# A change to a kernel

A Trainium2 kernel in raw Bass. Each change is traced through the code before it is run; then its result is given, and at the end why.

## The inputs

From the reference program:

~~~python
kernel_name = 'mk_vit_tower_d1_tok_img256_r4_731083'
~~~

The reference program's inputs, by name, type and shape:

~~~text
x: float32 [64, 1, 224, 224]
L0_tok_weight: float32 [1600, 64]
L0_tok_bias: float32 [64]
L0_attn_w_qkv: float32 [192, 64]
L0_attn_b_qkv: float32 [192]
L0_attn_w_proj: float32 [64, 64]
L0_attn_b_proj: float32 [64]
L0_attn_scale: float32 []
L0_attn_riem_scale: float32 []
L0_attn_grassman_scale: float32 []
L0_attn_bn_gamma: float32 [24]
L0_attn_bn_beta: float32 [24]
L0_attn_bn_mean: float32 [24]
L0_attn_bn_var: float32 [24]
L0_attn_conv_w: float32 [8, 24]
L0_attn_conv_b: float32 [8]
L0_ffn_router_w1: float32 [64, 32]
L0_ffn_router_b1: float32 [32]
L0_ffn_router_w2: float32 [32, 6]
L0_ffn_router_b2: float32 [6]
L0_ffn_expert_w1: float32 [6, 64, 64]
L0_ffn_expert_b1: float32 [6, 64]
L0_ffn_expert_w2: float32 [6, 64, 64]
L0_ffn_expert_b2: float32 [6, 64]
L0_ffn_expert_w3: float32 [6, 64, 64]
L0_ffn_expert_b3: float32 [6, 64]
~~~

## The kernel

This version passes the check below. Parts that the changes do not touch are left out, as marked.

~~~python
from contextlib import ExitStack
import concourse.bass as bass
from concourse import mybir
B, IMG = 64, 224
PH, PW, SH, SW = 64, 25, 64, 12
NH = (IMG - PH) // SH + 1
NW = (IMG - PW) // SW + 1
N = NH * NW
C, H = 64, 8
D = C // H
E, RH = 6, 32
EPS = 1e-5
PAIRS = B // 2
COLS = PAIRS * N
GROUPS = 4
GP = PAIRS // GROUPS
GN = GP * N
# ... lines 18 to 21 left out
QM = (QB + 1) * NI
XW = SW * (NW - 1) + PW
SP = GP // 2
SN = SP * N
STEPS = 2 * GROUPS
STRIPS = SP * NH
PER = NW + 2
RAWS, ROWS = 3, 2
XG = STRIPS * PER * SW
HS = STRIPS // 2
EN = HS * NW
# ... lines 33 to 39 stand in the diff
TT = 2 * N
T2 = PAIRS // 2
BP = PAIRS // 2
BT = T2 // 2
EW = 2 * E
ROUTE_LOGITS = 3
ROUTE_TOP = ROUTE_LOGITS + 3 + 3 * (E - 1) + 2
ROUTE_ALL = ROUTE_TOP + 9
def _columns():
    at, where = 0, {}
    for name, n in [("tok", TOK), ("vec", 32),
                    ("ident", 128), ("eye64", 64), ("center", 128), ("avg", 128), ("headmask", H), ("eye8", D * D),
                    ("wq", 128), ("wk", 128), ("wv_a", C), ("wv_b", C),
                    ("conv", 3 * HI), ("wproj", 128), ("wr1", 2 * RH), ("wr2", 2 * E), ("b3", 128), ("erow", EW),
                    ("w1", 3 * 128), ("w2", 3 * 128), ("w3", 3 * C)]:
# ... lines 55 to 62 left out
def vit_tower_kernel(nc, x, wpack, out):
# ... lines 64 to 69 left out
    with ExitStack() as ctx:
# ... lines 71 to 73 left out
        bank = [PS[:, 512 * i:512 * (i + 1)] for i in range(8)]
# ... lines 75 to 81 left out
        def tap(u, r):
            a = (0 if u % 2 == r else TOK) + (u // 2) * C
            return taps[64 * r:64 * r + 64, a:a + C]
# ... lines 85 to 92 left out
        KBD = sb("kbd", [128, PAIRS * 2 * N])
        VBD = sb("vbd", [128, PAIRS * H * 2 * (D + 1)])
        xc = sb("centered", [128, 2 * GN])
        sq = sb("square", [128, 2 * GN])
        var_eps = sb("var_eps", [TT, 2 * GROUPS * 8])
        rstd = sb("rstd", [TT, 2 * GROUPS * 8])
        minus_half = sb("minus_half", [128, 8])
        tokens_qk = sb("tokens_qk", [128, 2 * 4 * 128])
        grams_0 = sb("grams_0", [128, 8 * C + D * 32])
# ... lines 102 to 109 left out
        w3s = sb("w3_swapped", [128, 3 * C])
        b2s = sb("b2_swapped", [128, 3])
        wt = sb("weights_t", [2 * EW, 2 * GN], f32r)
        erows = sb("erows", [2 * EW, EW * C], f32r)
        kbd = KBD[:, :].rearrange("p (a k n) -> p a k n", a=PAIRS, k=2)
        vbd = VBD[:, :].rearrange("p (a h g d) -> p a h g d", a=PAIRS, h=H, g=2)
# ... lines 116 to 126 left out
        gmask = [grams_0[:, u * 4 * C:(u + 1) * 4 * C] for u in range(2)]
        cgram = grams_0[:, 8 * C:8 * C + D * 32]
# ... lines 129 to 141 left out
        osb = part(0, T2 * 2 * C)
# ... lines 143 to 152 left out
        NR = 2 * E * BT
        rt = [part(1, NR) for _ in range(7)]
        r1 = [part(1, 2 * BT) for _ in range(4)]
        outt = [part(1, GN) for _ in range(2)]
        S = {n: ctx.enter_context(nc.semaphore(n)) for n in """
            w_embed w_rest w_late pix0 pix1 pix2 pix3 pix4 pix5 pix6 pix7 taps_done sort_v sort_a raw_pads embed gelu_done prep prep_pow
            half_s xc_done sq_done cen_mm var_mm eps_s pow_s bc_mm xn_done
            zero_vbd zero_bdm pads
            q_mm k_mm q_done k_done kbd_k tok_tr v_mm qk_tok_done v_tok_done
            gram_mm gmask_done cgram_done atop_cp atop_mm g_mm aug_done elim pivots qr_pow lu linv_done sel_mm
            mstep z_mm ik_cp sel_cp z_cp bd_done kp_mm kp_done cvec_mm cvec
# ... lines 164 to 181 left out
        def to_phases(eng, copy, e, lo, hi, done):
# ... lines 183 to 185 left out
            if g >= ROWS:
                eng.wait_ge(S["embed"], g - ROWS + 1)
            src = raw(e).rearrange("p (s c u) -> p u s c", s=2, u=SW)
            copy(phases(g)[:, lo:hi, :, k, :], src[:, lo:hi]).then_inc(S[done], 1)
        def norm_parts(buf, g, tag=""):
            a = (GROUPS * (tag == "2") + g) * 8
            return buf[:, a:a + 8]
        @block.sync
        def _(sp):
            early = COL["wproj"][0]
            sp.dma_start(taps[:, 0:TOK], wpack[:, 0:TOK]).then_inc(S["w_embed"], 16)
            for e in range(STEPS):
# ... lines 198 to 201 left out
                for s in range(2):
                    b0 = s * PAIRS + e * SP
# ... lines 204 to 208 left out
                if e == 3:
                    sp.dma_start(W[:, 0:early - TOK], wpack[:, TOK:early]).then_inc(S["w_rest"], 16)
            sp.dma_start(W[:, early - TOK:], wpack[:, early:NCOLS]).then_inc(S["w_late"], 16)
            for g in range(GROUPS):
                sp.wait_ge(S["tiles_out"], g + 1)
                tiles = osb[0:TT, g * 4 * 2 * C:(g + 1) * 4 * 2 * C].rearrange("p (t h c) -> p h t c", h=2, c=C)
# ... lines 215 to 218 left out
            sp.wait_ge(S["stored"], 16 * 2 * GROUPS)
        @block.gpsimd
        def _(pool):
# ... lines 222 to 251 left out
            def keys(b):
                for g in (2 * b, 2 * b + 1):
                    pool.wait_ge(S["k_done"], g + 1)
                    pool.tensor_copy(kbd[:, g * GP:(g + 1) * GP, 0, :],
                                     k_sb[:, gcols(g)].rearrange("p (a n) -> p a n", n=N)).then_inc(S["kbd_k"], 1)
            def block_queries(s, u, wait):
                if wait:
                    pool.wait_ge(S["dots"], s - 1)
                qv = q_sb[:, ds(s * N, QB * NI)].rearrange("p (c i) -> p c i", i=NI)
                pool.tensor_tensor(qbd[u][:, :].rearrange("p (c h i) -> p c h i", c=QB, h=H),
                                   qv.unsqueeze(2).to_broadcast([128, QB, H, NI]),
                                   w("headmask").unsqueeze(1).unsqueeze(3).to_broadcast([128, QB, H, NI]),
                                   ALU.mult).then_inc(S["qbd_ready"], 1)
            def second_products():
                pool.wait_ge(S["sel_cp"], 1)
                pool.wait_ge(S["z_mm"], 1)
# ... lines 268 to 283 left out
            def second_blocks():
# ... lines 285 to 288 left out
                for g in range(2):
                    for half in range(2):
                        r = slice(64 * half, 64 * half + 64)
                        dst = bdm[r, g * GP * 128:(g + 1) * GP * 128].rearrange("p (a c) -> p a c", c=128)
                        pool.tensor_tensor(dst[:, :, 64 * half:64 * half + 64].rearrange("p a (h c) -> p a h c", c=D),
                                           z[r, g * GP:(g + 1) * GP, :].unsqueeze(2).to_broadcast([64, GP, H, D]),
                                           w("headmask")[r].unsqueeze(1).unsqueeze(3).to_broadcast([64, GP, H, D]),
                                           ALU.mult).then_inc(S["bd_done"], 1)
            inverse_std(0)
            inverse_std(1)
            first_eight(0)
            pool.wait_ge(S["atop_cp"], 2)
            keys(0)
            pool.wait_ge(S["kbd_k"], 2)
            pool.wait_ge(S["sort_v"], SHARED_STEPS)
            pool.wait_ge(S["sort_a"], ALL_SORTS)
# ... lines 305 to 319 stand in the diff
                    for k in range(2):
                        for i in range(2):
                            pool.tensor_copy(er_[:, i, :, k, :],
                                             we[:, i, :, k if i == 0 else 1 - k].unsqueeze(2).to_broadcast([2 * EW, 3, C]))\
                                .then_inc(S["erows_done"], 1)
                    pool.wait_ge(S["erows_done"], 4)
                elif s == 12:
                    second_products()
                elif s == 14:
                    second_blocks()
                    pool.wait_ge(S["bd_done"], 8)
                elif s == 25:
# ... lines 332 to 335 left out
        def steady(step, lo, hi):
            for s in range(lo, hi):
                step(s, s % 2, True)
        @block.scalar
        def _(act):
            def squares_ln(g):
# ... lines 342 to 344 left out
                nc.scalar.activation(slot(sq, g), bank[2][:, 0:GN], ACT.Square).then_inc(S["sq_done"], 1)
# ... lines 346 to 350 left out
            def center(g):
                if g >= 2:
                    act.wait_ge(S["xn_done"], g - 1)
                nc.scalar.activation(slot(xc, g), bank[2][:, 0:GN], ACT.Copy).then_inc(S["xc_done"], 1)
# ... lines 355 to 362 left out
            def gelu(g):
                act.wait_ge(S["w_rest"], 16)
                act.wait_ge(S["embed"], g + 1)
                for r in range(2):
                    src = embed_bank(g, r)[:, 0:2 * EN].rearrange("p (e a j) -> p e a j", e=2, j=NW)
                    dst = h_sb[:, gcols(g)].rearrange("p (e a i j) -> p e a i j", e=2, a=SP, i=NH)
                    nc.scalar.activation(dst[:, :, :, r, :], src[:, :, 0:SP, :], ACT.Gelu,
                                         bias=vec("tok_bias")).then_inc(S["gelu_done"], 1)
                    nc.scalar.activation(dst[:, :, 2 * r:2 * r + 2, 2, :], src[:, :, SP:HS, :], ACT.Gelu,
                                         bias=vec("tok_bias")).then_inc(S["gelu_done"], 1)
            def queries(g):
                act.wait_ge(S["q_mm"], g + 1)
                nc.scalar.activation(q_sb[:, gcols(g)], bank[4][:, 0:GN], ACT.Identity,
                                     bias=vec("bq")).then_inc(S["q_done"], 1)
            def keys(g):
                act.wait_ge(S["k_mm"], g + 1)
                nc.scalar.activation(k_sb[:, gcols(g)], bank[5][:, 0:GN], ACT.Identity,
                                     bias=vec("bk")).then_inc(S["k_done"], 1)
            def value_tokens(g):
                act.wait_ge(S["zero_vbd"], 3)
                act.wait_ge(S["v_mm"], g + 1)
# ... lines 384 to 390 stand in the diff
                if t >= 2:
                    act.wait_ge(S["gram_mm"], t - 1)
                nc.scalar.activation(qk_tok[t % 2], bank[4 + t % 2][0:64 + N, :], ACT.Copy).then_inc(S["qk_tok_done"], 1)
            def grass_keys(b):
                for g in (2 * b, 2 * b + 1):
                    act.wait_ge(S["kp_mm"], g + 1)
                    nc.scalar.activation(kbd[:, g * GP:(g + 1) * GP, 1, :],
                                         bank[KEY_BANKS[b][g % 2]][:, 0:GN].rearrange("p (a n) -> p a n", n=N),
                                         ACT.Copy).then_inc(S["kp_done"], 1)
            act.wait_ge(S["w_embed"], 16)
            nc.scalar.activation(taps[0:64, TOK:2 * TOK], taps[64:128, 0:TOK], ACT.Copy).then_inc(S["taps_done"], 1)
# ... lines 402 to 407 left out
            sort(5)
            gelu(1)
            queries(0)
            squares_ln(1)
            center(1)
            qk_tokens(0)
            qk_tokens(1)
            sort(6)
            queries(1)
            sort(7, 0)
            qk_tokens(2)
# ... lines 419 to 427 stand in the diff
            gelu(3)
            queries(2)
            keys(2)
            squares_ln(3)
# ... lines 432 to 442 stand in the diff
                act.wait_ge(S["dots"], s + 1)
                src = bank_pair(0, 128, 8 * N)
                e = er[u][:, 0:8 * N].rearrange("p (g c n) -> p g c n", g=2, n=N)
                r = er[u][:, 8 * N:24 * N].rearrange("p (g c) -> p g c", g=2)
                nc.scalar.activation(e, src.rearrange("p g (c k n) -> p g c k n", k=2, n=N)[:, :, :, 0, :],
                                     ACT.Copy).then_inc(S["sq3"], 1)
                nc.scalar.activation(r, src, ACT.Square).then_inc(S["sq3"], 1)
            def exponentials(s, u, wait):
                act.wait_ge(S["sub_s"], s + 1)
                if wait:
                    act.wait_ge(S["tr_s"], s - 1)
# ... lines 454 to 463 left out
            def heads_out(s):
                act.wait_ge(S["ot_s"], s + 1)
                if s + 1 < PAIRS:
# ... lines 467 to 469 left out
            def step(s, u, steady=False):
                if steady or 3 <= s < PAIRS + 3:
                    keys_out(s - 3, 1 - u, steady or s >= 5)
                if steady or 2 <= s < PAIRS + 2:
                    exponentials(s - 2, u, steady or s >= 4)
                if steady or s >= 5:
                    heads_out(s - 5)
                if steady or s < PAIRS:
                    squares(s, u, steady or s >= 2)
# ... lines 479 to 517 left out
                if g >= 2:
                    act.wait_ge(S["third"], 3 * (g - 1))
                lo, hi = slice(0, 64), slice(64, 128)
                a, b = h2[2 * (g % 2)], h2[2 * (g % 2) + 1]
                cols = slice(j * GN, (j + 1) * GN)
                nc.scalar.activation(a[lo, cols], bank[2][lo, 0:GN], ACT.Relu, bias=vec(f"b2_{j}")[lo]).then_inc(S["h2a_done"], 1)
                nc.scalar.activation(a[hi, cols], bank[3][hi, 0:GN], ACT.Relu, bias=vec(f"b2_{j}")[hi]).then_inc(S["h2a_done"], 1)
                if m < SHARED:
                    nc.scalar.activation(b[hi, cols], bank[2][hi, 0:GN], ACT.Relu, bias=b2s[hi, j:j + 1]).then_inc(S["h2b_act"], 1)
            def tiles_out(g):
                act.wait_ge(S["out_tr"], g + 1)
                nc.scalar.activation(osb[0:TT, g * 8 * C:(g + 1) * 8 * C], output_bank(g)[0:TT, 0:8 * C],
# ... lines 530 to 538 stand in the diff
            nc.scalar.activation(iqk, bank[6][:, 0:256], ACT.Copy).then_inc(S["sel_cp"], 1)
            steady(step, 11, 13)
            act.wait_ge(S["z_mm"], 2)
            nc.scalar.activation(zcols, bank[7][:, 0:D * BP], ACT.Copy).then_inc(S["z_cp"], 1)
            steady(step, 13, 15)
            grass_keys(1)
            steady(step, 15, 18)
            swap_halves()
            steady(step, 18, 20)
            for s in range(20, PAIRS + 5):
                step(s, s % 2)
                if s == 21:
                    squares_ln2(0)
                    squares_ln2(1)
                elif s == 26:
                    router_hidden(0)
                elif s == 27:
                    router_logits(0)
                elif s == 28:
                    router_exp(0, 0)
                elif s == 30:
                    router_exp(0, 1)
                elif s == 32:
                    weights_out(0)
                elif s == PAIRS + 2:
                    hidden_first(0)
                elif s == PAIRS + 3:
# ... lines 566 to 597 left out
        def _(dve):
# ... lines 599 to 610 left out
            def variance_eps(g, var_bank, tag=""):
                dve.wait_ge(S[f"var{tag}_mm"], g + 1)
                nc.vector.tensor_scalar(norm_parts(var_eps, g, tag), bank[var_bank][0:TT, 500:508], EPS, None,
                                        ALU.add).then_inc(S[f"eps{tag}_s"], 1)
            def scale_ln(g):
                dve.wait_ge(S["bc_mm"], g + 1)
                dve.wait_ge(S["xc_done"], g + 1)
                nc.vector.tensor_tensor(n_sb[:, gcols(g)], slot(xc, g), bank[3][:, 0:GN], ALU.mult).then_inc(S["xn_done"], 1)
# ... lines 619 to 626 left out
            def gram_blocks(t):
                dve.wait_ge(S["gram_mm"], t // 2 + 1)
                if t >= 2:
                    dve.wait_ge(S["cgram_done"], t - 1)
                if t == BT:
                    dve.wait_ge(S["g_mm"], 1)
                gm = gmask[t % 2].rearrange("p (a h d) -> p a h d", a=4, h=H)
                nc.vector.tensor_tensor(gm, bank[GRAM_BANKS[t % 2]][:, 0:4 * C].rearrange("p (a h d) -> p a h d", a=4, d=D),
                                        w("headmask").unsqueeze(1).unsqueeze(3).to_broadcast([128, 4, H, D]),
                                        ALU.mult).then_inc(S["gmask_done"], 1)
                dve.wait_ge(S["gmask_done"], t + 1)
                nc.vector.tensor_reduce(cgram.rearrange("p (d a) -> p a d", d=D)[:, 4 * (t % BT):4 * (t % BT) + 4, :],
                                        gm.rearrange("p a h d -> p a d h"), AX, ALU.add).then_inc(S["cgram_done"], 1)
# ... lines 640 to 647 left out
            def qr_load(b):
                if b == 0:
                    dve.wait_ge(S["w_rest"], 16)
# ... lines 651 to 700 left out
                                        sg.rearrange("p (h d) -> p h d", h=4).unsqueeze(3).to_broadcast([128, 4, D, D]),
                                        ALU.mult).then_inc(S["linv_done"], 1)
            def q_times_k(b):
                dve.wait_ge(S["sel_mm"], b + 1)
                J = D // 2
                link(nc.vector.tensor_copy(ik, bank[SELECT_BANK[b]][:, 128:256]), "ik_cp")
                iqv = bank[SELECT_BANK[b]][:, 0:128].rearrange("p (h j c) -> p h j c", h=4, j=J)
                ikv = ik.rearrange("p (h j c) -> p h j c", h=4, j=J)
                for j in range(J):
                    nc.vector.tensor_tensor(prods[:, j * 256:(j + 1) * 256].rearrange("p (h c a) -> p h c a", h=4, c=D),
                                            iqv[:, :, j, :].unsqueeze(3).to_broadcast([128, 4, D, D]),
# ... lines 712 to 728 stand in the diff
                        nc.vector.tensor_tensor(dst[:, :, 64 * half:64 * half + 64].rearrange("p a (h c) -> p a h c", c=D),
                                                z[r, g * GP:(g + 1) * GP, :].unsqueeze(2).to_broadcast([64, GP, H, D]),
                                                w("headmask")[r].unsqueeze(1).unsqueeze(3).to_broadcast([64, GP, H, D]),
                                                ALU.mult).then_inc(S["bd_done"], 1)
            dve.wait_ge(S["w_embed"], 16)
            nc.vector.tensor_copy(taps[64:128, TOK:2 * TOK], taps[0:64, 0:TOK]).then_inc(S["taps_done"], 1)
            for e in range(4):
                sort(e)
            dve.wait_ge(S["w_rest"], 16)
            link(nc.vector.tensor_scalar(mixc[0:HI, 0:3], vec("var_0", HI, 3), EPS, None, ALU.add), "prep")
            dve.wait_ge(S["prep_pow"], 1)
# ... lines 740 to 749 left out
            variance_eps(0, 3)
# ... lines 751 to 753 left out
            scale_ln(0)
            sort(5)
            keys(0)
            variance_eps(1, 3)
            gram_blocks(0)
            gram_blocks(1)
            scale_ln(1)
            keys(1)
            gram_blocks(2)
            gram_blocks(3)
            sort(6)
            for t in range(4, BT):
                gram_blocks(t)
            qr_load(0)
            for j in range(D - 1):
                eliminate(j)
            qr_scale(0)
            signs(0)
            for j in range(1, D):
                signs(j)
                if j == 1:
                    variance_eps(2, 3)
# ... lines 776 to 789 stand in the diff
                if wait:
                    dve.wait_ge(S["exp_s"], s - 1)
                a = bank_pair(2, 128, 4 * N).rearrange("p r (a n) -> p r a n", n=N)
                nc.vector.reduce_max(rmax[u].rearrange("p (r a) -> p r a", r=2), a, AX).then_inc(S["rmax_s"], 1)
                dve.wait_ge(S["rmax_s"], s + 1)
                nc.vector.tensor_scalar(rmaxc[u], rmax[u], cvec, None, ALU.add).then_inc(S["rmaxc_s"], 1)
                dve.wait_ge(S["rmaxc_s"], s + 1)
                nc.vector.scalar_tensor_tensor(tb[u].rearrange("p (r a n) -> p r a n", r=2, n=N), a, cvec,
                                               rmaxc[u].rearrange("p (r a) -> p r a", r=2).unsqueeze(3)
                                               .to_broadcast([128, 2, 4, N]),
                                               ALU.add, ALU.subtract).then_inc(S["sub_s"], 1)
# ... lines 801 to 813 left out
            def step(s, u, steady=False, between=None):
                if between is not None:
                    between()
                if steady or 1 <= s < PAIRS + 1:
                    row_max(s - 1, 1 - u, steady or s >= 3)
                if steady or 3 <= s < PAIRS + 3:
                    normalise(s - 3, 1 - u, steady or s >= 4)
# ... lines 821 to 836 left out
            def bc(a):
                return a[0:TT, :].unsqueeze(2).to_broadcast([TT, 2 * BT, E])
# ... lines 839 to 867 left out
            def route_weights(b):
# ... lines 869 to 874 left out
                dst = whl[0:TT, b * BT * 2 * EW:(b + 1) * BT * 2 * EW].rearrange("p (t k e) -> p t k e", k=2, e=EW)
# ... lines 876 to 893 left out
            def add_residual(g):
                dve.wait_ge(S["third"], 3 * (g + 1))
                if g >= 2:
                    dve.wait_ge(S["out_tr"], g - 1)
                nc.vector.tensor_tensor(outt[g % 2], output_bank(g)[:, 0:GN], k_sb[:, gcols(g)], ALU.add).then_inc(S["outt_done"], 1)
            def factorise(i):
                if i < D - 1:
                    eliminate(i)
                elif i == D - 1:
                    qr_scale(1)
                elif i < 2 * D:
# ... lines 905 to 916 stand in the diff
            steady(step, 14, 20)
            mid = {29: lambda: route_rank(0, 0), 30: lambda: route_rank(0, 1), 32: lambda: route_weights(0)}
            for s in range(20, PAIRS + 3):
                step(s, s % 2, False, mid.get(s))
                if s == 20:
                    residual(0)
                elif s == 21:
                    center2(0)
                    center2(1)
                elif s == 22:
                    variance_eps(0, 6, "2")
                    variance_eps(1, 7, "2")
                elif s == 24:
                    scale_ln2(0)
                    scale_ln2(1)
                elif s == 28:
# ... lines 933 to 940 left out
            variance_eps(2, 6, "2")
            variance_eps(3, 7, "2")
# ... lines 943 to 977 left out
        def _(pe):
            def embed(g, u0, u1):
                if u0 == 0:
                    pe.wait_ge(S["sort_v"], min(2 * g + 2, SHARED_STEPS))
                    if g == 0:
                        pe.wait_ge(S["taps_done"], 2)
                    elif g >= 2:
                        pe.wait_ge(S["gelu_done"], 4 * (1 if g == 2 else 3))
                    if g == GROUPS - 1:
                        pe.wait_ge(S["sort_a"], ALL_SORTS)
                for u in range(u0, u1):
                    if u == DVE_PHASES[2 * g] and g < GROUPS - 1:
                        pe.wait_ge(S["sort_a"], 2 * g + 2)
                    j = u // SW
                    for r in range(2):
                        rr = slice(64 * r, 64 * r + 64)
                        for s in range(2):
                            src = phases(g)[rr, u % SW, s].rearrange("p k (a j) -> p (k a) j", j=PER)[:, :, j:j + NW]
                            last = nc.tensor.matmul(embed_bank(g, r)[64 * s:64 * s + 64, 0:2 * EN], tap(u, r), src,
                                                    start=(u == 0), stop=(u == PW - 1))
                if u1 == PW:
                    last.then_inc(S["embed"], 1)
# ... lines 1000 to 1007 left out
            def broadcast(g, bc_bank, tag=""):
                pe.wait_ge(S[f"pow{tag}_s"], g + 1)
                for t in range(4):
                    for half in range(2):
                        r = norm_parts(rstd, g, tag)[:, 2 * t + half:2 * t + half + 1].to_broadcast([TT, C])
# ... lines 1013 to 1015 left out
            def center1(g):
                pe.wait_ge(S["gelu_done"], 4 * (g + 1))
                if g >= 1:
                    pe.wait_ge(S["xc_done"], g)
                    pe.wait_ge(S["sq_done"], g)
                if g == 2:
                    pe.wait_ge(S["aug_done"], 2)
                center(g, 2, h_sb)
            def variance1(g):
                pe.wait_ge(S["sq_done"], g + 1)
                if g >= 1:
                    pe.wait_ge(S["xn_done"], g)
                if g == 2:
                    pe.wait_ge(S["aug_done"], 3)
                variance(g, 3)
            def broadcast1(g):
                broadcast(g, 3)
            def q_and_k(g):
                pe.wait_ge(S["xn_done"], g + 1)
                if g == 0:
                    pe.wait_ge(S["cvec"], 1)
                if g >= 1:
                    pe.wait_ge(S["qk_tok_done"], 2 * g)
                nc.tensor.matmul(bank[4][:, 0:GN], w("wq"), n_sb[:, gcols(g)], start=True, stop=True).then_inc(S["q_mm"], 1)
                nc.tensor.matmul(bank[5][:, 0:GN], w("wk"), n_sb[:, gcols(g)], start=True, stop=True).then_inc(S["k_mm"], 1)
            def tokens(t):
                pe.wait_ge(S["q_done"], t // 2 + 1)
                pe.wait_ge(S["k_done"], t // 2 + 1)
                if t >= 2:
                    pe.wait_ge(S["qk_tok_done"], t - 1)
                for a in range(2):
                    for k, src in enumerate((q_sb, k_sb)):
                        for half in range(2):
                            p = 4 * t + 2 * half + a
                            last = nc.tensor.matmul(bank[4 + t % 2][64 * half:64 * half + N, (2 * a + k) * 128:(2 * a + k + 1) * 128],
                                                    src[:, p * N:(p + 1) * N], ident, start=True, stop=True)
                last.then_inc(S["tok_tr"], 1)
# ... lines 1053 to 1067 stand in the diff
                pe.wait_ge(S["qk_tok_done"], t + 1)
                if t == 0:
# ... lines 1070 to 1077 stand in the diff
                            blk = qk_tok[t % 2][64 * u:64 * u + N, a * 128 + 64 * half:a * 128 + 64 * half + 64]
                            last = nc.tensor.matmul(bank[GRAM_BANKS[u]][64 * half:64 * half + 64, a * C:(a + 1) * C], blk, blk,
                                                    start=True, stop=True)
                last.then_inc(S["gram_mm"], 1)
            def to_rows(dst, src):
                for n in range(D):
                    for r0 in range(0, 128, 32):
                        last = nc.tensor.matmul(dst[r0:r0 + 32, n * 32:(n + 1) * 32], src[:, n * 32:(n + 1) * 32],
                                                ident[:, r0:r0 + 32], start=True, stop=True)
                return last
            def first_rows(b):
                pe.wait_ge(S["atop_cp"], 2 * b + 2)
                if b == 0:
                    pe.wait_ge(S["xc_done"], 2)
                    pe.wait_ge(S["sq_done"], 2)
                else:
                    pe.wait_ge(S["gmask_done"], 2 * BT)
                to_rows(bank[2 + 4 * b], atop).then_inc(S["atop_mm"], 1)
            def gram_rows(b):
                pe.wait_ge(S["cgram_done"], (b + 1) * BT)
                pe.wait_ge(S["xn_done"], 2 * (b + 1))
                to_rows(bank[3 + 4 * b], cgram).then_inc(S["g_mm"], 1)
            def select_q_and_k(b):
                pe.wait_ge(S["linv_done"], b + 1)
                if b == 0:
                    pe.wait_ge(S["gelu_done"], 4 * GROUPS)
                else:
                    pe.wait_ge(S["v_tok_done"], 2 * GROUPS)
                li = linv.rearrange("p (h r) -> p h r", h=4)
                for k in range(2):
                    for jh in range(2):
                        last = nc.tensor.matmul(bank[SELECT_BANK[b]][64 * jh:64 * jh + 64, k * 128:(k + 1) * 128], ident[:, k:128:2],
                                                li[:, :, jh * 32:(jh + 1) * 32], start=True, stop=True)
                last.then_inc(S["sel_mm"], 1)
            def m_to_columns(b):
                pe.wait_ge(S["mstep"], (D // 2 + 2) * (b + 1))
                for c in range(D):
                    for i in range(4):
                        last = nc.tensor.matmul(bank[COLUMN_BANK[b]][32 * i:32 * i + 32, c * BP:(c + 1) * BP], mmat[:, c * 32:(c + 1) * 32],
                                                w("eye64")[:, BP * i:BP * (i + 1)], start=True, stop=True)
                last.then_inc(S["z_mm"], 1)
            def grass_keys(b):
                for g in (2 * b, 2 * b + 1):
                    pe.wait_ge(S["bd_done"], 4 * b + 2 * (g % 2) + 2)
                    if g % 2 == 1:
                        pe.wait_ge(S["bd_done"], 4 * b + 4)
                    for a in range(GP):
                        p = g * GP + a
                        i = (g % 2) * GP + a
                        for half in range(2):
                            last = nc.tensor.matmul(bank[KEY_BANKS[b][g % 2]][64 * half:64 * half + 64, a * N:(a + 1) * N],
                                                    bdm[:, i * 128 + 64 * half:i * 128 + 64 * half + 64],
                                                    k_sb[:, p * N:(p + 1) * N], start=True, stop=True)
                    last.then_inc(S["kp_mm"], 1)
# ... lines 1132 to 1142 left out
            embed(0, 0, 25)
            pe.wait_ge(S["w_rest"], 16)
            embed(1, 0, 10)
            center1(0)
            cvec()
            embed(1, 10, 15)
            variance1(0)
            embed(1, 15, 23)
            broadcast1(0)
            embed(1, 23, 25)
            q_and_k(0)
            center1(1)
            tokens(0)
            variance1(1)
            tokens(1)
            gram(0)
            broadcast1(1)
            q_and_k(1)
            gram(1)
            embed(2, 0, 3)
            tokens(2)
            tokens(3)
            embed(2, 3, 5)
            gram(2)
            embed(2, 5, 8)
            gram(3)
# ... lines 1169 to 1207 stand in the diff
            def all_dots(s, u, wait):
                pe.wait_ge(S["qbd_ready"], s + 1)
                if wait:
                    pe.wait_ge(S["sq3"], 2 * s)
                for c in range(NC4):
                    for r in range(2):
                        x = block_at(c, r)
                        for g in range(2):
                            rows = slice(64 * g, 64 * g + 64)
                            last = nc.tensor.matmul(bank[g][64 * r:64 * r + 64, c * 2 * N:(c + 1) * 2 * N],
                                                    qbd[u][rows, x * HI:(x + 1) * HI], KBD[rows, ds(s * 2 * N, 2 * N)],
# ... lines 1219 to 1258 left out
            def out_transposes(s, u, wait):
                pe.wait_ge(S["on_s"], 2 * s + 2)
                if s == PAIRS - 1:
# ... lines 1262 to 1264 left out
            def step(s, u, steady=False):
                if steady or s < PAIRS:
                    all_dots(s, u, steady or s >= 1)
                if steady or 1 <= s < PAIRS + 1:
                    mixing(s - 1, 1 - u, steady or s >= 2)
                if steady or 3 <= s < PAIRS + 3:
                    values(s - 3, 1 - u, steady or s >= 4)
                if steady or 2 <= s < PAIRS + 2:
                    transposes(s - 2, u, steady or s >= 3)
                if steady or s >= 4:
                    out_transposes(s - 4, u, steady or s >= 5)
# ... lines 1276 to 1304 left out
            def router_transposes(b):
                pe.wait_ge(S["lg_done"], 2 * b + 2)
                for t in range(BT):
# ... lines 1308 to 1343 left out
            def spread(m, half):
                g, j = divmod(m, 3)
                if m == 0 and half == 0:
                    pe.wait_ge(S["on_s"], 2 * PAIRS)
# ... lines 1348 to 1352 left out
                elif m == 6:
# ... lines 1354 to 1357 left out
                col = (E * half + 2 * j) * C
                nc.tensor.matmul(spread_bank(m, half)[:, 0:GN], erows[:, col:col + 128], slot(wt, g),
                                 start=True, stop=True).then_inc(S["spread"], 1)
            def third_layer(m):
# ... lines 1362 to 1364 left out
                        pe.wait_ge(S["tiles_out"], 1)
                    nc.tensor.matmul(output_bank(g)[:, 0:GN], w("b3", 2 * EW), slot(wt, g).bitcast(f32), start=True, stop=False)
                pe.wait_ge(S["scaled"], 2 * m + 2)
                pe.wait_ge(S["swapped"], 4)
                for half in range(2):
                    wk = w("w3") if half == 0 else w3s
                    last = nc.tensor.matmul(output_bank(g)[64 * half:64 * half + 64, 0:GN], wk[:, j * C:(j + 1) * C],
                                            h2[(2 * g + half) % 4][:, j * GN:(j + 1) * GN], start=False, stop=(j == 2))
                last.then_inc(S["third"], 1)
            def output_tiles(g):
                pe.wait_ge(S["outt_done"], g + 1)
# ... lines 1376 to 1385 stand in the diff
            step(11, 1, True)
            step(12, 0, True)
            m_to_columns(1)
            step(13, 1, True)
            step(14, 0, True)
# ... lines 1391 to 1396 stand in the diff
            for s in range(20, PAIRS + 4):
                step(s, s % 2)
                if s in after:
                    after[s](0)
                elif s == PAIRS + 1:
                    layer1(0)
                elif s == PAIRS + 2:
                    layer2(0)
            layer1(1)
            project(1)
            spread(0, 0)
# ... lines 1408 to 1464 left out
def _pack(np, f):
# ... lines 1466 to 1469 left out
    tok = f["L0_tok_weight"].reshape(PH, PW, C)
    ta = at("tok").reshape(128, WO, C)
# ... lines 1472 to 1480 left out
    for i, n in enumerate(("bq", "bk", "bv")):
        V[:, VEC[n]] = rep(bqkv[i * C:(i + 1) * C], 2)
# ... lines 1483 to 1497 left out
    for half in range(2):
# ... lines 1499 to 1503 left out
        at("wq")[s, s] = f["L0_attn_w_qkv"][0:C].T
        at("wk")[s, s] = f["L0_attn_w_qkv"][C:2 * C].T
        at(("wv_a", "wv_b")[half])[s, :] = f["L0_attn_w_qkv"][2 * C:].T
# ... lines 1507 to 1516 left out
    for e in range(E):
# ... lines 1518 to 1520 left out
        at("w3")[r:r + 64, (e // 2) * C:(e // 2 + 1) * C] = f["L0_ffn_expert_w3"][e]
# ... lines 1522 to 1527 left out
def kernel(**inputs):
# ... lines 1529 to 1537 left out
    out = nc.dram_tensor("out_0_dram", (B, N, C), f32, kind="ExternalOutput").ap()
# ... lines 1539 to 1541 left out
~~~

## The check

Each version is built for the chip and then run in the instruction-level simulator with its race detector on. The run must end, and the outputs must be finite and agree with the reference within bounds. A version can fail by a data race, a semaphore race, a deadlock, NaN or inf, wrong values, a read of memory that it has not written, or a refusal by the build. The simulator fills memory that was never written with NaN and refuses most reads of bytes that still belong to an earlier tile. The race detector takes semaphore waits and drains, with what follows from them, as order. Queue order serves between TensorE's matmuls and transposes, except in the row-tile case below; on another engine it does not order a compute instruction's write after an earlier compute instruction's read, whatever the distance. It also counts as data races, when nothing orders them, two engines on one PSUM bank and 32-partition quadrant, reads included; two matmuls from different row tiles of one tiling mode into one bank and quadrant; and two Pool instructions in which different Q7 cores both read or both write the same 16 partitions, the cores being counted from each operand's start partition. A wait on an engine's compute instruction covers its earlier compute instructions. Most reads of SBUF or PSUM bytes last written under another tensor's name are refused, padding included.

## Change 1, to the kernel above

~~~diff
--- before.py
+++ after.py
@@ -33,7 +33,7 @@
 BG = 2 * XG
 DVE_PHASES = (8, 8, 8, 8, 8, 8, 8, 0)
 SHARED_STEPS, ALL_SORTS = 7, 7 + 3
-GRAM_BANKS = (7, 6)
+GRAM_BANKS, VALUE_BANKS = (7, 6), (2, 3, 6, 6)
 SELECT_BANK, COLUMN_BANK, KEY_BANKS = (0, 6), (1, 7), ((0, 1), (6, 7))
 WO = (PW + 1) // 2
 TOK = WO * C
@@ -305,15 +305,17 @@
             pool.memset(bdm, 0.0).then_inc(S["zero_bdm"], 1)
             pool.wait_ge(S["zero_bdm"], 1)
             inverse_std(2)
+            pool.wait_ge(S["w_rest"], 16)
+            block_queries(0, 0, False)
+            block_queries(1, 1, False)
             inverse_std(3)
             first_eight(1)
             pool.wait_ge(S["atop_cp"], 4)
             keys(1)
             pool.wait_ge(S["kbd_k"], GROUPS)
-            pool.wait_ge(S["w_rest"], 16)
             pool.wait_ge(S["w_late"], 16)
-            for s in range(PAIRS):
-                block_queries(s, s % 2, s >= 2)
+            for s in range(2, PAIRS):
+                block_queries(s, s % 2, True)
                 if s == 9:
                     er_ = erows.rearrange("p (i j k c) -> p i j k c", i=2, j=3, k=2)
                     we = w("erow", 2 * EW).rearrange("p (i j k) -> p i j k", i=2, j=3)
@@ -384,7 +386,7 @@
                 for half in range(2):
                     r = slice(64 * half, 64 * half + N)
                     nc.scalar.activation(vbd[r, g * GP:(g + 1) * GP, :, half, 0:D],
-                                         bank[6][r, :].rearrange("p (a h d) -> p a h d", a=GP, d=D),
+                                         bank[VALUE_BANKS[g]][r, :].rearrange("p (a h d) -> p a h d", a=GP, d=D),
                                          ACT.Copy).then_inc(S["v_tok_done"], 1)
             def qk_tokens(t):
                 act.wait_ge(S["tok_tr"], t + 1)
@@ -419,9 +421,7 @@
             qk_tokens(3)
             sort(7, 1)
             sort(7, 2)
-            value_tokens(0)
             gelu(2)
-            value_tokens(1)
             squares_ln(2)
             center(2)
             pivot_roots(0)
@@ -432,11 +432,11 @@
             center(3)
             qk_tokens(4)
             qk_tokens(5)
+            value_tokens(0)
+            value_tokens(1)
+            grass_keys(0)
             queries(3)
             keys(3)
-            grass_keys(0)
-            qk_tokens(6)
-            qk_tokens(7)
             def squares(s, u, wait):
                 if wait:
                     act.wait_ge(S["mix"], s - 1)
@@ -530,9 +530,12 @@
                                      ACT.Copy).then_inc(S["tiles_out"], 1)
             for s in range(6):
                 step(s, s % 2)
+                if s == 0:
+                    qk_tokens(6)
+                    qk_tokens(7)
                 if s in (3, 4):
                     value_tokens(s - 1)
-                if s == 4:
+                if s == 5:
                     pivot_roots(1)
             steady(step, 6, 11)
             act.wait_ge(S["sel_mm"], 2)
@@ -712,17 +715,19 @@
                                             ikv[:, :, j, :].unsqueeze(2).to_broadcast([128, 4, D, D]),
                                             ALU.mult).then_inc(S["mstep"], 1)
                 count["mstep"] = J
+                variance_eps(3, 3)
                 dve.wait_ge(S["mstep"], count["mstep"])
                 link(nc.vector.tensor_tensor(prods[:, 0:512], prods[:, 0:512], prods[:, 512:1024], ALU.add), "mstep")
                 link(nc.vector.tensor_tensor(mmat.rearrange("p (c h a) -> p h c a", c=D, h=4),
                                              prods[:, 0:256].rearrange("p (h c a) -> p h c a", h=4, c=D),
                                              prods[:, 256:512].rearrange("p (h c a) -> p h c a", h=4, c=D),
                                              ALU.add), "mstep")
-            def block_m(b):
-                dve.wait_ge(S["z_mm"], b + 1)
-                dve.wait_ge(S["zero_bdm"], 1)
+            def block_m(b, g):
+                if g == 0:
+                    dve.wait_ge(S["z_mm"], b + 1)
+                    dve.wait_ge(S["zero_bdm"], 1)
                 z = bank[COLUMN_BANK[b]][:, 0:D * BP].rearrange("p (c a) -> p a c", c=D)
-                for g in range(2):
+                if True:
                     for half in range(2):
                         r = slice(64 * half, 64 * half + 64)
                         dst = bdm[r, g * GP * 128:(g + 1) * GP * 128].rearrange("p (a c) -> p a c", c=128)
@@ -776,14 +781,12 @@
                 elif j == 4:
                     scale_ln(2)
             signed_inverse(0)
-            variance_eps(3, 3)
+            q_times_k(0)
             gram_blocks(8)
+            block_m(0, 0)
+            scale_ln(3)
+            block_m(0, 1)
             gram_blocks(9)
-            scale_ln(3)
-            q_times_k(0)
-            block_m(0)
-            for t in range(10, 2 * BT):
-                gram_blocks(t)
             cvec = mixc[:, 15:16]
             def row_max(s, u, wait):
                 dve.wait_ge(S["mix"], s + 1)
@@ -905,12 +908,15 @@
                     signs(i - D)
                 else:
                     signed_inverse(1)
-            at_step = {0: ((), (0,)), 1: ((), (1,)), 2: ((2,), (3,)), 3: ((4,), (5,)), 4: ((6,), (7,)), 5: ((8,), (9,)), 6: ((10,), (11,)),
-                       7: ((12,), (13,)), 8: ((14,), (15,)), 9: ((), (16,))}
+            at_step = {3: ((), (0, 1)), 4: ((2,), (3,)), 5: ((4,), (5, 6)), 6: ((7,), (8,)), 7: ((9,), (10,)), 8: ((11,), (12,)),
+                       9: ((13,), (14,)), 10: ((15,), (16,))}
             for s in range(0, 14):
                 mid, after = at_step.get(s, ((), ()))
                 step(s, s % 2, s >= 6, lambda: [factorise(i) for i in mid])
-                if s == 0:
+                if s <= 2:
+                    gram_blocks(10 + 2 * s)
+                    gram_blocks(11 + 2 * s)
+                if s == 2:
                     qr_load(1)
                 for i in after:
                     factorise(i)
@@ -1053,15 +1059,17 @@
             def values_of(g):
                 pe.wait_ge(S["xn_done"], g + 1)
                 if g == 0:
-                    pe.wait_ge(S["gmask_done"], BT)
+                    pe.wait_ge(S["xc_done"], GROUPS)
+                    pe.wait_ge(S["sq_done"], GROUPS)
+                elif g == 1:
+                    pe.wait_ge(S["xn_done"], GROUPS)
                 else:
                     pe.wait_ge(S["v_tok_done"], 2 * g)
-                if g >= 2:
                     pe.wait_ge(S["aug_done"], 5)
                 for a in range(GP):
                     c = slice((g * GP + a) * N, (g * GP + a + 1) * N)
                     for half in range(2):
-                        last = nc.tensor.matmul(bank[6][64 * half:64 * half + N, a * C:(a + 1) * C],
+                        last = nc.tensor.matmul(bank[VALUE_BANKS[g]][64 * half:64 * half + N, a * C:(a + 1) * C],
                                                 n_sb[:, c], w("wv_a" if half == 0 else "wv_b"), start=True, stop=True)
                 last.then_inc(S["v_mm"], 1)
             def gram(t):
@@ -1070,8 +1078,6 @@
                     pe.wait_ge(S["gelu_done"], 8)
                 if t > 0:
                     pe.wait_ge(S["gmask_done"], 2 * t)
-                if t == BT // 2:
-                    pe.wait_ge(S["v_tok_done"], 4)
                 for a in range(4):
                     for half in range(2):
                         for u in range(2):
@@ -1169,39 +1175,28 @@
             first_rows(0)
             embed(2, 8, 10)
             gram_rows(0)
-            embed(2, 10, 12)
-            values_of(0)
-            embed(2, 12, 25)
-            values_of(1)
-            embed(3, 0, 4)
+            embed(2, 10, 25)
+            embed(3, 0, 5)
             center1(2)
-            embed(3, 4, 8)
+            embed(3, 5, 8)
             variance1(2)
             embed(3, 8, 20)
             broadcast1(2)
             embed(3, 20, 25)
             q_and_k(2)
+            center1(3)
             tokens(4)
-            center1(3)
+            select_q_and_k(0)
+            variance1(3)
             gram(4)
             tokens(5)
-            variance1(3)
-            select_q_and_k(0)
+            m_to_columns(0)
+            values_of(0)
             broadcast1(3)
-            m_to_columns(0)
-            q_and_k(3)
+            values_of(1)
             grass_keys(0)
             gram(5)
-            tokens(6)
-            tokens(7)
-            gram(6)
-            gram(7)
-            first_rows(1)
-            gram_rows(1)
-            pe.wait_ge(S["kp_done"], 2)
-            pe.wait_ge(S["kbd_k"], GROUPS)
-            pe.wait_ge(S["v_tok_done"], 4)
-            pe.wait_ge(S["gelu_done"], 4 * GROUPS)
+            q_and_k(3)
             def block_at(c, r):
                 x = 4 * r + 2 * (c % 2) + (c // 2 if r == 0 else 1 - c // 2)
                 return min(x, QB - 1)
@@ -1376,10 +1371,22 @@
                 for t in range(4):
                     last = nc.tensor.transpose(output_bank(g)[0:TT, t * 2 * C:(t + 1) * 2 * C], outt[g % 2][:, t * TT:(t + 1) * TT], ident)
                 last.then_inc(S["out_tr"], 1)
+            pe.wait_ge(S["kp_done"], 2)
+            pe.wait_ge(S["kbd_k"], 2)
             step(0, 0)
-            for s in range(1, 6):
+            tokens(6)
+            tokens(7)
+            gram(6)
+            pe.wait_ge(S["v_tok_done"], 4)
+            step(1, 1)
+            gram(7)
+            pe.wait_ge(S["qk_tok_done"], 8)
+            for s in range(2, 6):
                 step(s, s % 2)
-                if s in (3, 4):
+                if s == 2:
+                    first_rows(1)
+                    gram_rows(1)
+                elif s in (3, 4):
                     values_of(s - 1)
             steady(step, 6, 11)
             select_q_and_k(1)
@@ -1391,6 +1398,7 @@
             grass_keys(1)
             step(15, 1, True)
             pe.wait_ge(S["kp_done"], 4)
+            pe.wait_ge(S["kbd_k"], GROUPS)
             steady(step, 16, 20)
             after = {20: project, 21: center2, 22: variance2, 24: broadcast2, 26: router_hidden, 27: router_logits, 28: router_transposes,
                      32: route_weights}
~~~

### Trace

1. Hunks in order.
   - `VALUE_BANKS = (2, 3, 6, 6)` is added.
   - Pool: `block_queries(0)` and `(1)` move ahead of `inverse_std(3)`, behind a `w_rest` wait. The loop starts at 2.
   - ACT `value_tokens` reads `VALUE_BANKS[g]`. Groups 0 and 1 follow `qk_tokens(5)`, and `grass_keys(0)` precedes `queries(3)`. `qk_tokens(6)` and `(7)` follow step 0, and `pivot_roots(1)` follows step 5.
   - DVE: `variance_eps(3, 3)` goes into `q_times_k`, `block_m` is split by g, `gram_blocks(10..15)` go into steps 0 to 2, and `at_step` shifts.
   - PE: `values_of` gets new banks and waits, and `gram` loses its `v_tok_done` wait. The prologue is reordered, `tokens(6)`, `tokens(7)`, `gram(6)`, `gram(7)`, `first_rows(1)` and `gram_rows(1)` enter the steps, and `kbd_k` 4 is awaited before step 16.

2. Numbers: NH=3, NW=17, N=51, PAIRS=32, GP=8, GN=408, BT=8, BP=16. A value group fills 8*64 = 512 columns, exactly one bank.

3. Is bank 2 free for `values_of(0)`? Its earlier users are the centred sums. `squares_ln(3)` and `center(3)` are the last readers, and the waits `xc_done` 4 and `sq_done` 4 cover them. ACT issues both before `value_tokens(0)`. The earlier `first_rows(0)` content was covered by `aug_done` 2 in `center1(2)`. Free.

4. Is bank 3 free for `values_of(1)`? Columns 500:508 are read by `variance_eps(3,3)` and columns 0:408 by `scale_ln(3)`. Both are DVE work, the second later, and `xn_done` 4 covers both. `scale_ln(3)` needs `bc_mm` 4, and `broadcast1(3)` stands before `values_of(1)` on PE, so the wait can be met. The next writer of banks 2 and 3 is `mixing(0)` in PE step 1, after the new wait `v_tok_done` 4 (two increments for each of groups 0 and 1).

5. Bank 6: could `gram(4)` collide with values now that its wait is gone? Groups 0 and 1 no longer use bank 6. Group 2 waits for `v_tok_done` 4 and `aug_done` 5. `center1(2)` needs 2 for bank 2 and `variance1(2)` needs 3 for bank 3, so 5 is batch 1's load of the bank 6 rows, placed ahead of bank 7. `first_rows(1)` itself waits for `gmask_done` 16, so the gram readers of bank 6 are finished.

6. Does `variance_eps(3, 3)` inside `q_times_k(b)` run twice? The function sets `count["mstep"] = J` regardless of b. Batch 1 is produced on Pool by `second_products`, after `sel_cp`, and by `second_blocks`. The printed DVE calls show only `q_times_k(0)`. The read runs once, after `var_mm` 4. PE issues `variance1(3)` right after `select_q_and_k(0)`, with `sq_done` 4 and `xn_done` 3 available (`scale_ln(2)` is at j == 4). No cycle there.

7. Prologue cycle test.
   - PE `center1(3)` needs `gelu_done` 16, `xc_done` 3 and `sq_done` 3. ACT has these without any later PE work.
   - `tokens(4)` needs `q_done` 3. `gram(4)` needs `qk_tok_done` 5 and `gmask_done` 8.
   - `m_to_columns(0)` needs `mstep` 4+2 = 6. DVE reaches it before `gram_blocks(8)`.
   - DVE `gram_blocks(8)` needs `gram_mm` 5 and `g_mm` 1, then `block_m(0,0)` needs `z_mm` 1, all issued earlier on PE.
   - `grass_keys(0)` needs `bd_done` 2, then 4. `scale_ln(3)` sits between them and depends on `broadcast1(3)`, already issued.
   - `gram(5)` needs `gmask_done` 10, given by `gram_blocks(9)` after `block_m(0,1)`.
   - `q_and_k(3)` needs `qk_tok_done` 6. ACT then reaches `queries(3)` after `kp_mm` 2. All meet.

8. Banks 0 and 1: grass keys write bank 0 while DVE may still read z in bank 1, a different bank. Bank 1 is written only after `bd_done` 4. Step 0's dots wait for `kp_done` 2, so ACT has read both. DVE's selection read of bank 0 precedes `mstep` 6, hence `z_mm`.

9. Steps 0 to 2.
   - PE step 0 needs `qbd_ready` 1, already given. ACT `squares(0)` then permits `qk_tokens(6)`, which needs `tok_tr` 7, and `tokens(6)` follows PE step 0. `tokens(6)` needs `q_done` 4 and `k_done` 4, covering the readers of banks 4 and 5.
   - `gram(6)` needs `gmask_done` 12 from DVE trip 0 (t = 10, 11), which needs `gram_mm` 6 from `gram(5)`.
   - PE step 1 gives `mix` 1 for DVE `row_max(0)`. DVE then does t = 12, 13 with `gram_mm` 7. `gram(7)` needs `gmask_done` 14, given there.
   - PE waits `qk_tok_done` 8 before step 2's transposes, which covers banks 4 and 5.
   - PE step 2 supplies `mix` 2. DVE does t = 14, 15, PE `first_rows(1)` gets 16, and `gram_rows(1)` gets `cgram_done` 16. `qr_load(1)` then follows.

10. Step 2 needs `qbd_ready` 3, which sits behind Pool `first_eight(1)` and `keys(1)`. If `first_eight(1)` needed `gram_blocks(15)`, a cycle would form through `mix` 2. Its body is left out. PE treats `atop` separately from `cgram`: `first_rows` waits on `atop_cp`, while only `gram_rows` waits on `cgram_done`. The name points to the first eight tokens, available at `q_done`/`k_done` 4. The printed lines show no cycle. `keys(1)` needs `k_done` 4, given before ACT's steps.

11. Do the early `block_queries` read finished `q_sb`? DVE makes `k_done` 1 and 2. Pool has passed `inverse_std(2)`, whose input follows `variance1(2)` on PE. That is behind `tokens(2)`, which waited for `q_done` 2. s = 0 and 1 read only columns near 0 to 107, inside group 0. `headmask` lies in the `w_rest` part. Where `qbd` lies relative to the phase buffers still read by `embed(3, 8, 25)` is in left-out lines, and nothing printed shows an overlap.

12. KBD: pairs 0 to 15 need `kbd_k` 2 and `kp_done` 2, both awaited before step 0. Pair 16 needs the later groups, and `kbd_k` 4 and `kp_done` 4 stand before step 16. `vbd` groups 2 and 3 are complete by `v_tok_done` 8 in `select_q_and_k(1)`.

13. Factorisation: the list runs 0 to 16 with none missing. Eliminations 0 to 6 end after DVE step 5, scaling (7) is inside step 6, and 16 comes after step 10. ACT's `pivot_roots(1)` after step 5 waits on DVE's scaling (7), ahead of the waits of its step 6 and behind step 5, whose printed waits reach at most PE step 5 and ACT step 4. `select_q_and_k(1)` precedes PE step 11, and `linv_done` 2 arrives after DVE step 10. It meets.

14. Weighing: the printed waits close each bank transfer and each cycle. The riskiest new access is `values_of(1)` overwriting bank 3, closed by `pe.wait_ge(S["xn_done"], GROUPS)`. What remains is the placement of `qbd` and the step buffers, and the body of `first_eight`, all unprinted. A pass is forecast.

Verdict before the run: it passes the check (chance of passing: 77 in 100).

### Result

The version passed the check.

## Why change 1 passed

A near version deadlocked:

~~~text
DeadlockException: Deadlock detected!
simulate(): machine quiescent with 57 timeline(s) still parked — deadlock:
  core 0 I-114: parked on SemWait { wait: SyncWait { sync_type: semaphore, id: 210, ant_name: Some("tiles_out"), wait_mode: sem_ge_imm, wait_value: Some(1), wait_reg: None }, receive_overhead_ns: 0 }
  core 0 I-1320: parked on SemWait { wait: SyncWait { sync_type: semaphore, id: 166, ant_name: Some("mix"), wait_mode: sem_ge_imm, wait_value: Some(2), wait_reg: None }, receive_overhead_ns: 7 }
[cut]
~~~

From that version to this one:

~~~diff
--- before.py
+++ after.py
@@ -1381,10 +1381,11 @@
             step(1, 1)
             gram(7)
-            first_rows(1)
-            gram_rows(1)
             pe.wait_ge(S["qk_tok_done"], 8)
             for s in range(2, 6):
                 step(s, s % 2)
-                if s in (3, 4):
+                if s == 2:
+                    first_rows(1)
+                    gram_rows(1)
+                elif s in (3, 4):
                     values_of(s - 1)
             steady(step, 6, 11)
~~~

The tightest place is where the second batch's row products enter PE's steps. `first_rows(1)` waits for `gmask_done` 16 (2 * BT, BT = 8), and `gram_rows(1)` waits for `cgram_done` 16. On DVE the last two blocks, t = 14 and 15, come only after `step(2)`. That step's `row_max(1)` first waits for `mix` 2, which `mixing(1)` in PE's step 2 is there to supply. PE must therefore issue step 2 before it waits for 16. The line `if s == 2:` after `step(s, s % 2)` does this.

The near version called `first_rows(1)` and `gram_rows(1)` right after `gram(7)`, ahead of step 2. PE then held at `gmask_done` 16 with only 14 given. DVE waited for `mix` 2, and PE could not reach the instruction that gives it. The message's I-1320, parked on `mix` with value 2, is likely DVE's `row_max(1)`; the message names no engine. I-114, parked on `tiles_out` 1, fits the sync engine's output wait, a consequence.

The earlier blocks fit as well: `gram(6)` needs 12, given after DVE step 0, and `gram(7)` needs 14, given after DVE step 1, whose printed wait on PE's steps is `mix` 1; blocks 12 and 13 also need `gram_mm` 7, which `gram(6)` gives. The deciding rule is the code's own waits and the in-order issue of each queue.

The trace in hindsight. Step 9 decided it: it followed `mix` 2 to t = 14 and 15 and on to `gmask_done` 16 with `first_rows(1)` after PE step 2, which is exactly the order the near version broke. Step 14 ranked bank 3 as the riskiest access instead; that is a judgement, and its closing wait stands.

Step 10 rested on the left-out body of `first_eight`, step 11 on the left-out placement of `qbd` and on an unprinted read width, and step 5 on left-out `aug_done` increments. The pass shows no deadlock through `first_eight(1)` and no race or wrong value from the early query blocks in the simulator. It settles nothing about a chip run, which is not run.

To carry over. When work that waits on another engine's later blocks is moved into interleaved steps, check for each such wait that the step feeding the other engine's preceding wait has already been issued on the waiting queue.
